# A change to a kernel

A Trainium2 kernel in Tile. Each change is traced through the code before it is run; then its result is given, and at the end why.

## The inputs

From the reference program:

~~~python
kernel_name = 'mk_gnn_ffn_d4_gnn_r16_bab3b4'
~~~

The reference program's inputs, by name, type and shape:

~~~text
x: float32 [625, 512]
src: int32 [20000]
dst: int32 [20000]
edge_attr_4: float32 [20000, 4]
edge_attr_8: float32 [20000, 8]
L0_gnn_W1: float32 [512, 512]
L0_gnn_b1: float32 [512]
L0_gnn_W2: float32 [512, 512]
L0_gnn_b2: float32 [512]
L0_ffn_Ws: float32 [512, 8]
L0_ffn_bs: float32 [8]
L0_ffn_W1: float32 [8, 512, 128]
L0_ffn_b1: float32 [8, 128]
L0_ffn_W2: float32 [8, 128, 512]
L0_ffn_b2: float32 [8, 512]
L1_gnn_W_up0: float32 [128, 128]
L1_gnn_W_up1: float32 [128, 128]
L1_gnn_W_mlp1: float32 [8, 64]
L1_gnn_W_mlp2: float32 [64, 64]
L1_gnn_W_mlp3: float32 [64, 64]
L1_gnn_W_mlp4: float32 [64, 512]
L1_gnn_W_out0: float32 [256, 128]
L1_gnn_W_out1: float32 [256, 128]
L1_ffn_W1: float32 [128, 512]
L1_ffn_b1: float32 [128]
L1_ffn_W2: float32 [128, 128]
L1_ffn_b2: float32 [128]
L1_ffn_W3: float32 [512, 128]
L1_ffn_b3: float32 [512]
L2_gnn_W: float32 [512, 1024]
L2_gnn_b: float32 [512]
L2_ffn_W_ih: float32 [4, 2048, 512]
L2_ffn_W_hh: float32 [4, 2048, 512]
L2_ffn_b_ih: float32 [4, 2048]
L2_ffn_b_hh: float32 [4, 2048]
L2_ffn_W_sel: float32 [4, 1536]
L2_ffn_b_sel: float32 [4]
L3_gnn_W_l: float32 [512, 512]
L3_gnn_b_l: float32 [512]
L3_gnn_W_r: float32 [512, 512]
L3_gnn_gamma: float32 [512]
L3_gnn_beta: float32 [512]
L3_ffn_w_q: float32 [512, 512]
L3_ffn_keys: float32 [8, 256, 2, 32]
L3_ffn_weight_down_embed: float32 [4096, 512]
L3_ffn_weight_up_embed: float32 [4096, 512]
~~~

## The kernel

This version passes the check below. Parts that the changes do not touch are left out, as marked.

~~~python
import math
from contextlib import ExitStack
import concourse.bass as bass
import concourse.tile as tile
from concourse import mybir
from concourse.bass import ds
from concourse.masks import make_identity
from concourse._compat import with_exitstack
F32 = mybir.dt.float32
BF16 = mybir.dt.bfloat16
F16 = mybir.dt.float16
I32 = mybir.dt.int32
# ... lines 13 to 18 left out
PE = mybir.EngineType.PE
DVE = mybir.EngineType.DVE
N = 625
# ... lines 22 to 28 left out
NG = EJ // EG
# ... lines 30 to 34 left out
def kernel_body(ctx: ExitStack, tc: tile.TileContext, a: dict, out: bass.AP):
    nc = tc.nc
    keep = ctx.enter_context(tc.tile_pool(name="keep", bufs=1))
    dram = ctx.enter_context(tc.tile_pool(name="dram", bufs=1, space=DRAM))
# ... lines 39 to 42 left out
    ident = keep.tile([128, 128], F32, name="ident")
    make_identity(nc, ident)
    ones = keep.tile([128, 128], F32, name="ones")
# ... lines 46 to 51 left out
    hall = adjm[:, 0:4 * N].rearrange("p (t b) -> p t b", b=4)
# ... lines 53 to 88 left out
    with tc.tile_pool(name="w0", bufs=1) as w0:
# ... lines 90 to 109 left out
        with tc.tile_pool(name="ab1", bufs=1) as ab1, tc.tile_pool(name="ab", bufs=4) as ab:
# ... lines 111 to 118 left out
            for o, w in HALVES:
                with tc.tile_pool(name="abps", bufs=1, space=PSUM) as abps:
                    acc = [abps.tile([P, w], F32, name=f"adj{i}") for i in range(NT)]
                    for j in range(EJ):
                        hs = ab.tile([P, N], F16, name="hs")
# ... lines 124 to 132 left out
        with tc.tile_pool(name="l0", bufs=1) as l0, tc.tile_pool(name="l0w", bufs=2) as l0w, \
                tc.tile_pool(name="l0ps", bufs=2, space=PSUM) as psum:
# ... lines 135 to 211 left out
    up = dram.tile([N, 512], F32, name="up")
    with tc.tile_pool(name="l1", bufs=1) as l1:
# ... lines 214 to 239 left out
        with tc.tile_pool(name="l1u", bufs=1) as l1u, tc.tile_pool(name="l1uw", bufs=2) as l1uw, \
                tc.tile_pool(name="l1ups", bufs=2, space=PSUM) as psum:
# ... lines 242 to 308 left out
        with tc.tile_pool(name="ed", bufs=1) as ed, \
# ... lines 310 to 324 left out
            with tc.tile_critical(), ExitStack() as sems:
                te, ac, ve, gp = nc.tensor, nc.scalar, nc.vector, nc.gpsimd
                h3w = h3T.rearrange("p g e -> p (g e)")
                def semaphore(name):
                    return sems.enter_context(nc.semaphore(f"l1_{name}"))
                def take(engine, sem, n):
                    engine.wait_ge(sem, n).then_inc(sem, -n)
                p2d_t, p2d_s, p2a, p2e, e2p, a2p, a2p_h, d2a, d2p, d2d, d2g, g2g, g2d_arm = (semaphore(n) for n in (
# ... lines 333 to 341 left out
                ve.sem_inc(d2g, EG)
                for v in range(EG):
                    gp.inc_swdge_sem([g2d[v]], [16], mode="add")
                for i in range(NT):
                    name, only, cur, end = loop(gp, "g", i)
                    nc.br(name, engines=only)
                    with nc.body(name, valid_engines=only):
                        j = gp.snap(cur, min_val=0, max_val=EJ - EG)
                        for v in range(EG):
                            gp.tensor_copy(who[:, v:v + 1], src_i[:, ds(j + v, 1)]).wait_op(
                                d2g, v + 1, "sem-ge").then_inc(g2g, 1)
                            take(gp, g2g, 1)
                            gp.inc_swdge_sem([g2d[v]], [16], mode="sub")
                            gp.sem_inc(g2d_arm, 1)
# ... lines 356 to 363 left out
                for i in range(NT):
                    name, only, cur, end = loop(ve, "d", i)
                    nc.br(name, engines=only)
                    with nc.body(name, valid_engines=only):
                        j = ve.snap(cur, min_val=0, max_val=EJ - EG)
                        for v in range(EG):
# ... lines 370 to 372 left out
                            ve.tensor_scalar(hot[b], nodes[:, tok(i)], dst_f[:, ds(j + v, 1)], None,
                                             ALU.is_equal).wait_op(p2d_s, v + 1, "sem-ge")
# ... lines 375 to 378 left out
                            ve.scalar_tensor_tensor(d2, se[v][:, 2, :], y[2], d1, ALU.mult,
                                                    ALU.add).wait_op(
                                d2d, 3 * v + 1, "sem-ge").then_inc(d2d, 1)
                            ve.tensor_tensor(
                                aw[b], tp[b][:, 0:256].rearrange("p (k v) -> p k v", k=2),
                                se[v][:, 0:1, :].to_broadcast([P, 2, 128]), ALU.mult).wait_op(
                                p2d_t, v + 1, "sem-ge").then_inc(d2a, 1)
                            ve.scalar_tensor_tensor(d3, se[v][:, 3, :], y[3], d2, ALU.mult,
                                                    ALU.add).wait_op(
                                d2d, 3 * v + 2, "sem-ge").then_inc(d2d, 1)
# ... lines 389 to 392 left out
                            ve.tensor_tensor(msg[b][1][:, 0, :], tp[b][:, 384:512], d3,
                                             ALU.mult).wait_op(
                                d2d, 3 * v + 3, "sem-ge").then_inc(d2p, 1)
# ... lines 396 to 402 left out
                ac.sem_inc(e2p, 2)
                for i in range(NT):
# ... lines 405 to 407 left out
                    with nc.body(name, valid_engines=only):
                        j = ac.snap(cur, min_val=0, max_val=EJ - EG)
                        for v in range(EG):
                            b = v % 2
                            if v == 0:
                                ac.copy(h3g, h3w[:, ds(ac.snap(cg, min_val=0,
                                                               max_val=(NG - 1) * 2 * P),
                                                       2 * P)]).then_inc(a2p_h, 1)
                            ac.wait_ge(p2a, v + 1)
                            for m in range(4):
                                last = ac.activation(msg[b][0][:, m, :], aw[b][:, min(m, 1), :],
                                                     AF.Copy, scale=ea4[:, m, ds(j + v, 1)])
                                if m == 0:
                                    last.wait_op(d2a, v + 1, "sem-ge")
# ... lines 422 to 428 left out
                    flat = [ms[k][:, i].rearrange("p m v -> p (m v)") for k in range(2)]
# ... lines 430 to 433 left out
                    ac.copy(flat[1][:, 128:512], acc[i % 2][1][:, 128:512]).then_inc(e2p, 1)
                def radial(v):
# ... lines 436 to 438 left out
                    if v == 0:
                        mm.wait_op(a2p_h, 1, "sem-ge")
                    mm.then_inc(p2d_t, 1)
                def sums(i, v, n):
                    for k in range(2):
# ... lines 444 to 446 left out
                        mm.wait_op(d2p if k else a2p, n, "sem-ge").then_inc(p2d_s if k else p2a, 1)
                te.sem_inc(p2d_s, 2)
                te.sem_inc(p2a, 2)
# ... lines 450 to 481 left out
        with tc.tile_pool(name="l1ow", bufs=2) as l1ow, \
                tc.tile_pool(name="l1ops", bufs=2, space=PSUM) as psum:
# ... lines 484 to 501 left out
    with tc.tile_pool(name="w2", bufs=1) as w2:
# ... lines 503 to 505 left out
        with tc.tile_pool(name="rk", bufs=1) as rk, tc.tile_pool(name="rkw", bufs=3) as rkw:
# ... lines 507 to 526 left out
            hs = rk.tile([128, N], F32, name="hs")
            layernorm(rkw, y0, x[0:1, 0:1, :], 1)
            with tc.tile_pool(name="rkps0", bufs=1, space=PSUM) as psum:
# ... lines 530 to 551 left out
            df, big = (rk.tile([128, steps], F32, name=n) for n in ("df", "big"))
            cnt = rk.tile([128, 1], F32, name="moved")
            flag = rk.tile([1, 1], I32, name="flag")
            with tc.tile_pool(name="rkps", bufs=1, space=PSUM) as psum:
# ... lines 556 to 558 left out
                with tc.tile_critical(), ExitStack() as sems:
                    te, ac, ve = nc.tensor, nc.scalar, nc.vector
                    three = [PE, mybir.EngineType.Activation, DVE]
                    class Channel:
                        def __init__(self, name, reader):
                            self.sem = sems.enter_context(nc.semaphore(name))
                            self.reader, self.n = reader, 0
                        def mark(self, ins):
                            ins.then_inc(self.sem, 1)
                            self.n += 1
                            return self, self.n
                    def after(ins, token):
                        return ins.wait_op(token[0].sem, token[1], "sem-ge") if token else ins
                    def wait(engine, token):
                        return engine.wait_ge(token[0].sem, token[1])
# ... lines 574 to 576 left out
                    a2p, p2a, p2d, d2a, a2d, d2p, d2d = channels
# ... lines 578 to 582 left out
                    with nc.body("rk_sweep", valid_engines=three):
                        ready = [None] * 3
                        for old, new in ((vs[0], vs[1]), (vs[1], vs[0])):
# ... lines 586 to 592 left out
                            for s in range(4):
# ... lines 594 to 623 left out
                                elif s == 3:
# ... lines 625 to 632 left out
                                    for ch in chunks:
# ... lines 634 to 637 left out
                                        ready[ch] = d2a.mark(wait(ve, t))
# ... lines 639 to 649 left out
                        d2p.mark(wait(ve, dd))
                        ready = d2a.mark(wait(ve, dd))
# ... lines 652 to 657 left out
            with tc.tile_pool(name="rkps2", bufs=2, space=PSUM) as psum:
# ... lines 659 to 674 left out
        with tc.tile_pool(name="l2", bufs=1) as l2, tc.tile_pool(name="l2w", bufs=2) as l2w, \
                tc.tile_pool(name="l2ps", bufs=2, space=PSUM) as psum:
# ... lines 677 to 697 left out
        with tc.tile_pool(name="gxk", bufs=1) as gxk:
            nT = gxk.tile([128, NC, N], F32, name="nT")
            with tc.tile_pool(name="gxn", bufs=1) as gxn, \
                    tc.tile_pool(name="gxps0", bufs=2, space=PSUM) as psum:
# ... lines 702 to 704 left out
            with tc.tile_pool(name="gxw", bufs=2) as gxw, \
                    tc.tile_pool(name="gxps", bufs=3, space=PSUM) as psum:
# ... lines 707 to 722 left out
                for cb in range(16):
# ... lines 724 to 728 left out
                    for b in range(4):
                        col = bi[:, cb * 4 + b:cb * 4 + b + 1]
                        for o, w in HALVES:
                            ps = psum.tile([128, w], F32, name="mm")
                            product(ps, [(wih[:, c, b * 128:(b + 1) * 128], nT[:, c, o:o + w])
                                         for c in range(NC)])
                            if o == 0:
                                nc.vector.tensor_scalar(go[:, o:o + w, b], ps, col, None, ALU.add)
# ... lines 737 to 743 stand in the diff
            nc.vector.memset(xr, 0.0)
            nc.sync.dma_start(xr[0:M], bass.AP(tensor=xl.tensor, offset=xl.offset + 8,
                                          ap=[[8 * LC, M], [1, 8 * LC]]))
            wsel = ls.tile([128, 8, 8], F32, name="wsel")
            nc.sync.dma_start(wsel, a["L2_ffn_W_selhc"])
# ... lines 749 to 758 stand in the diff
            nc.vector.memset(ff, 0.0)
            h = ls.tile([128, 4, M], F32, name="h")
            hm = ls.tile([128, 4, 4, M], F32, name="hm")
            col = {n: ls.tile([128, w], F32, name=n) for n, w in
# ... lines 763 to 765 left out
            mbx = ls.tile([128, 4, M], F32, name="mbx")
            hot_m = ls.tile([128, M], F32, name="hot_m")
            gm = ls.tile([128, 4, 4, 4, M], F32, name="gm")
            g2 = ls.tile([128, 2, 8 * M], F32, name="g2")
            gs = ls.tile([128, 16 * M], F32, name="gs")
# ... lines 771 to 795 stand in the diff
            px = psum.tile([128, 512], F32, name="px")
            for t in (pig, pf, po, px):
                nc.vector.memset(t, 0.0)
            zero = ls.tile([1, 512], BF16, name="zero")
            nc.vector.memset(zero, 0.0)
            g0 = ls.tile([128, 4, 4], F32, name="g0")
            nc.sync.dma_start(g0, gx[:, 0:4, 0, :])
            c0, h0 = ls.tile([128, 4], F32, name="c0"), ls.tile([128, 4], F32, name="h0")
            s3 = [ls.tile([128, 4], F32, name=f"s3{i}") for i in range(3)]
            nc.scalar.activation(s3[0], g0[:, 0, :], AF.Sigmoid)
            nc.scalar.activation(s3[1], g0[:, 1, :], AF.Tanh)
            nc.vector.tensor_tensor(c0, s3[0], s3[1], ALU.mult)
            nc.scalar.activation(s3[1], c0, AF.Tanh)
            nc.scalar.activation(s3[2], g0[:, 3, :], AF.Sigmoid)
            nc.vector.tensor_tensor(h0, s3[1], s3[2], ALU.mult)
            nc.vector.tensor_copy(hall[:, 0, :], h0)
            nc.vector.tensor_copy(cs, c0.unsqueeze(2).to_broadcast([128, 4, M]))
            nc.vector.tensor_copy(h, h0.unsqueeze(2).to_broadcast([128, 4, M]))
            with tc.tile_critical(), ExitStack() as sems:
                def semaphore(name):
                    return sems.enter_context(nc.semaphore(f"ls_{name}"))
                def take(engine, sem, n):
                    engine.wait_ge(sem, n).then_inc(sem, -n)
# ... lines 819 to 827 stand in the diff
                    if half == 0:
                        engine.br_eq(go_on, 0, on_true=end, on_false=second)
                    else:
                        engine.br_ne(go_on, 0, on_true=first, on_false=end)
                te = nc.tensor
                at, left, any_r, hot_r, go_on, test = (te.alloc_register(f"ls_{n}") for n in (
# ... lines 834 to 854 left out
                def logits(of_h):
# ... lines 856 to 858 left out
                    for k in range(4):
# ... lines 860 to 862 left out
                        if k == 0:
                            mm.wait_op(d2p_h if of_h else a2p, 1, "sem-ge")
                    return mm
                def new_hot(engine, hot, most, test):
                    engine.reg_mov(hot, 0)
                    for c, bit in ((1, 7), (2, 11), (3, 15)):
                        engine.reg_alu(test, most, bit, ALU.logical_shift_right)
                        engine.reg_alu(test, test, 1, ALU.bitwise_and)
# ... lines 871 to 877 stand in the diff
                    logits(False)
                    te.br("ls_h")
                with nc.body("ls_h", valid_engines=only):
# ... lines 881 to 883 left out
                    with nc.body(f"ls_go{c}", valid_engines=only):
                        te.br_eq(hot_r, c, on_true=f"ls_hot{c}", on_false=nxt)
                order = (2, 0, 3, 1)
# ... lines 887 to 894 stand in the diff
                        te.br_eq(any_r, none, on_true=f"ls_one{c}", on_false="ls_more")
                    with nc.body(f"ls_one{c}", valid_engines=only):
                        te.br(f"ls_rest{c}")
                with nc.body("ls_more", valid_engines=only):
                    others(True)
                    te.wait_ge(d2p_o, 1)
                    te.reg_alu(test, any_r, 15 << 4 * order[0], ALU.bitwise_and)
# ... lines 902 to 925 left out
                for c in (1, 0, 2, 3):
                    with nc.body(f"ls_rest{c}", valid_engines=only):
                        for dst, o in ((pf, 256), (po, 384)):
                            mms = gates(c, hm[:, c], dst, o, 128, range(4), True, True)
                            if o == 256:
                                mms[0].wait_op(d2p_o, 1, "sem-ge")
                            mms[-1].then_inc(p2d, 1)
                        te.br("ls_next")
                with nc.body("ls_next", valid_engines=only):
                    for sem in (d2p_h, d2p_m, d2p_f, d2p_o, a2p):
                        take(te, sem, 1)
                    te.reg_add(at, at, 8)
                    te.reg_add(left, left, -1)
                    te.br_eq(left, 1, on_true="ls_count", on_false="ls_near")
                with nc.body("ls_count", valid_engines=only):
# ... lines 941 to 946 stand in the diff
                    te.br_eq(left, 0, on_true="ls_chunk", on_false="ls_step")
                with nc.body("ls_chunk", valid_engines=only):
                    te.reg_mov(left, CH)
# ... lines 950 to 956 left out
                with nc.body("ls_mid", valid_engines=only):
                    logits(False)
                    te.reg_load(go_on, flag.bitcast(I32)).wait_op(d2p_h, 1, "sem-ge")
                    te.br_eq(go_on, 0, on_true="ls_end0", on_false="ls_h")
                with nc.body("ls_pass", valid_engines=only):
                    te.reg_mov(at, 0)
                    te.reg_load(go_on, flag.bitcast(I32)).wait_op(d2p_e, 1, "sem-ge")
                    take(te, d2p_e, 1)
# ... lines 965 to 967 left out
                    te.br("ls_end")
                with nc.body("ls_end1", valid_engines=only):
# ... lines 970 to 977 stand in the diff
                class Count:
                    n = 0
                def mark(ins):
                    ins.then_inc(d2d, 1)
                    Count.n += 1
                    return Count.n
                def after(ins, n, sem=None):
                    return ins.wait_op(sem or d2d, n, "sem-ge")
# ... lines 986 to 988 left out
                    return t.rearrange("p (g b r) -> p g b r", g=g, r=32)[:, :, :, 0:M]
                def hot_input(o, g):
                    r = ve.snap(ring_v, min_val=0, max_val=GW * 28 + 4 * (CH - 1)) + o * GW
                    return ringv[:, ds(r, g * GW)].rearrange(
                        "p (g m r b) -> p g r b m", g=g, m=M, b=4)[:, :, 0]
                for sem in (d2p_h, d2d, a2d):
                    ve.sem_inc(sem, 1)
# ... lines 996 to 1001 stand in the diff
                with nc.body("ls_v", valid_engines=only_v):
                    Count.n = 1
                    n = mark(after(ve.max(mx, pl), 1, p2d))
# ... lines 1005 to 1013 stand in the diff
                                     ALU.mult).then_inc(d2p_o, 1)
                    take(ve, g2d, 2)
                    n = mark(ve.tensor_copy(mbx, mb))
                    ve.wait_ge(d2d, n).then_inc(d2g, 1)
                    ve.reg_load(any_v, cells.bitcast(I32))
                    ve.br_eq(any_v, none, on_true="ls_va", on_false="ls_vo")
                    begun = Count.n
                def last_gates(f_input, o_input):
                    n = mark(after(ve.transpose(col["tf"], pf[:, 0:128]), 4, p2d))
                    after(ve.tensor_tensor(gv(col["gf"], 1), tv(col["tf"], 1), f_input(), ALU.add),
                          n).then_inc(d2a, 1)
                    mark(after(ve.tensor_tensor(cc[:, 2:8 * M + 1:2], col["si"], col["tg"],
                                                ALU.mult), 2, a2d))
                    n = mark(after(ve.transpose(col["to"], po[:, 0:128]), 5, p2d))
                    ve.wait_ge(d2d, n)
                    after(ve.tensor_tensor_scan(cc[:, 0:8 * M], ff, cc[:, 1:8 * M + 1], 0.0,
                                                ALU.mult, ALU.add), 3, a2d).then_inc(d2a, 1)
                    ve.tensor_tensor(gv(col["go"], 1), tv(col["to"], 1), o_input(),
                                     ALU.add).then_inc(d2a, 1)
                with nc.body("ls_va", valid_engines=only_v):
# ... lines 1034 to 1037 left out
                    ve.sem_inc(d2d, begun + 10 - Count.n)
                    ve.br("ls_vt")
                with nc.body("ls_vo", valid_engines=only_v):
                    Count.n = begun
                    mark(ve.tensor_copy(hot_m, mbx.rearrange("p c m -> p (c m)")[:, ds(ve.snap(
                        hot_v, min_val=0, max_val=3) * M, M)]))
# ... lines 1044 to 1049 left out
                    ve.wait_ge(d2d, n)
# ... lines 1051 to 1053 left out
                    n = mark(ve.transpose(col["txf"], px[:, 256:512]))
                    ve.wait_ge(g2d, 2)
                    u = mark(after(ve.tensor_tensor(
                        gv(col["uf"]), tv(col["txf"]), gv(gs[:, 8 * M:16 * M]), ALU.add), n))
                    ve.wait_ge(d2d, u)
                    last_gates(lambda: gv(col["uf"][:, 0:4 * M], 1),
                               lambda: gv(col["uf"][:, 4 * M:8 * M], 1))
                    take(ve, p2d_x, 1)
                    assert Count.n == begun + 10, Count.n - begun
                    ve.br("ls_vt")
# ... lines 1064 to 1071 stand in the diff
                    take(ve, p2d, 5)
                    take(ve, d2d, Count.n)
                    ve.reg_add(ring_v, ring_v, 4)
                    ve.reg_add(left_v, left_v, -1)
                    t = ve.snap(t_v, min_val=0, max_val=LC - 1)
                    ve.reg_add(t_v, t_v, 1)
                    ve.br_eq(left_v, 0, on_true="ls_vl", on_false="ls_vh")
                with nc.body("ls_vl", valid_engines=only_v):
                    take(ve, s2d_e, 1)
# ... lines 1081 to 1086 stand in the diff
                    ve.br_eq(left_v, 0, on_true="ls_chunk_v", on_false="ls_v")
                with nc.body("ls_chunk_v", valid_engines=only_v):
                    ve.wait_ge(d2d, 1).then_inc(d2a_e, 1)
                    for sem in (d2g_e, d2s_e):
                        ve.sem_inc(sem, 1)
                    ve.reg_load(on_v, flag.bitcast(I32))
                    ve.reg_mov(left_v, CH)
                    most_of(ve, any_v, any_v)
# ... lines 1095 to 1103 stand in the diff
                    ve.reg_alu(ring_v, half_v, 16 * GW, ALU.mult)
                    ve.reg_alu(any_v, hot_v, 4 * GW, ALU.mult)
                    ve.reg_add(ring_v, ring_v, any_v)
                    take(ve, filled_v, 1)
                    ve.br_eq(t_v, LC, on_true="ls_pass_v", on_false="ls_go_v")
                with nc.body("ls_pass_v", valid_engines=only_v):
# ... lines 1110 to 1116 stand in the diff
                        n = mark(ve.tensor_copy(state_of[:, :, 0:1], first.unsqueeze(2)))
# ... lines 1118 to 1141 stand in the diff
                            d2a, 4 * u + 1, "sem-ge")
                        ac.activation(col["tg"], col["gig"][:, 4 * M:8 * M], AF.Tanh).then_inc(
                            a2d, 1)
                        ac.activation(ff[:, 1:8 * M:2], col["gf"], AF.Sigmoid).wait_op(
                            d2a, 4 * u + 2, "sem-ge").then_inc(a2d, 1)
                        ac.activation(col["tc"], cc[:, 1:8 * M + 1:2], AF.Tanh).wait_op(
                            d2a, 4 * u + 3, "sem-ge").then_inc(a2p, 1)
                        ac.activation(col["so"], col["go"], AF.Sigmoid).wait_op(
# ... lines 1150 to 1172 stand in the diff
                    with nc.body(f"ls_g{half}", valid_engines=only_g):
                        take(gp, filled, 1)
                        n = 0
                        for u in range(CH):
                            for g in range(2):
                                for q in range(2):
                                    ins = gp.tensor_tensor(
# ... lines 1180 to 1182 left out
                                        mbx.unsqueeze(2).to_broadcast([128, 4, 4, M]),
                                        ALU.mult)
                                    ins.wait_op(d2g, u + 1, "sem-ge").then_inc(g2g, 1)
                                gv = gm[:, :, 2 * g:2 * g + 2].rearrange(
                                    "p c g b m -> p c (g b m)")
                                gp.tensor_tensor(g2, gv[:, 0:2], gv[:, 2:4], ALU.add).wait_op(
                                    g2g, n + 2, "sem-ge").then_inc(g2g, 1)
                                gp.tensor_tensor(
# ... lines 1191 to 1214 stand in the diff
                        take(gp, d2g_e, 1)
                        gp.reg_load(on_g, flag.bitcast(I32)).then_inc(g2d_e, 1)
                        back(gp, on_g, half, "ls_g0", "ls_g1", "ls_gend")
                nc.switch_bb("ls_gend")
                sy = nc.sync
                on_s, next_s = sy.alloc_register("ls_on_s"), sy.alloc_register("ls_next_s")
                only_s = [mybir.EngineType.SP]
                gxv = gx[:, :, 1:N, :].rearrange("p c (m r) b -> p c m (r b)", m=M)
                def fill(half, r):
                    for c in range(16):
                        sy.dma_start(ring[:, half, c].rearrange("p m r b -> p m (r b)"),
                                     gxv[:, c, :, ds(r, 4 * CH)]).then_inc(landed, 16)
                    take(sy, landed, 16 * 16)
                    sy.sem_inc(filled, 1)
                    sy.sem_inc(filled_v, 1)
                sy.sem_inc(s2d_e, 1)
# ... lines 1231 to 1234 left out
                for half in (1, 0):
# ... lines 1236 to 1242 left out
                    with nc.body(f"ls_sw{half}", valid_engines=only_s):
                        take(sy, freed, 1)
                        take(sy, d2s_e, 1)
                        sy.reg_load(on_s, flag.bitcast(I32)).then_inc(s2d_e, 1)
                        back(sy, on_s, 1 - half, "ls_s1", "ls_s0", "ls_send")
                nc.switch_bb("ls_send")
    with tc.tile_pool(name="l3", bufs=1) as l3:
# ... lines 1250 to 1264 left out
        with tc.tile_pool(name="l3g", bufs=1) as l3g, tc.tile_pool(name="l3w", bufs=2) as l3w, \
                tc.tile_pool(name="l3ps", bufs=2, space=PSUM) as psum:
# ... lines 1267 to 1311 left out
        with tc.tile_pool(name="pr", bufs=1) as pr, tc.tile_pool(name="prw", bufs=2) as prw, \
                tc.tile_pool(name="prps", bufs=2, space=PSUM) as psum:
# ... lines 1314 to 1325 left out
            for t in range(NT):
# ... lines 1327 to 1332 left out
                for h in range(8):
# ... lines 1334 to 1352 left out
                    flat = sc.rearrange("p i j -> p (i j)")
# ... lines 1354 to 1369 left out
                pm = psum.tile([128, 2, P], F32, name="tr")
# ... lines 1371 to 1427 left out
~~~

## The check

Each version is built for the chip and then run in the instruction-level simulator with its race detector on. The run must end, and the outputs must be finite and agree with the reference within bounds. A version can fail by a data race, a semaphore race, a deadlock, NaN or inf, wrong values, a read of memory that it has not written, or a refusal by the build. The simulator fills memory that was never written with NaN and refuses most reads of bytes that still belong to an earlier tile. Tile gives a tile its slot at its first write; tiles of one tag take their slots in the order in which the code first writes them, while other ready work may be reordered; a deadlock over slots is found when the kernel is built.

## Change 1, to the kernel above

~~~diff
--- before.py
+++ after.py
@@ -737,7 +737,8 @@
                             else:
                                 nc.scalar.activation(go[:, o:o + w, b], ps, AF.Identity, bias=col)
                     nc.scalar.dma_start(gx[:, cb], go)
-        M, LC, CH = 8, (N - 1) // 8, 6
+        M, CH = 13, 4
+        LC = (N - 1) // M
         with tc.tile_pool(name="ls", bufs=1) as ls, \
                 tc.tile_pool(name="lsps", bufs=1, space=PSUM) as psum:
             xr = ls.tile([128, 8 * LC], F32, name="xr")
@@ -749,10 +750,11 @@
             ringv = ls.tile([128, 128 * M * CH + 4 * CH], F32, name="ring")
             ring = ringv[:, 0:128 * M * CH].rearrange("p (h c m r b) -> p h c m r b", h=2, c=16,
                                                       m=M, b=4)
-            NS = 2 * (LC // CH)
+            NS = LC // CH
             seen = ls.tile([128, NS * 8 * M], F32, name="seen")
-            nc.vector.memset(seen[:, 0:NS * 4 * M], 1e18)
-            nc.vector.memset(seen[:, NS * 4 * M:NS * 8 * M], -1e18)
+            nc.vector.memset(seen, 1e6)
+            now = ls.tile([128, 8 * M], F32, name="now")
+            nc.vector.memset(now, 2e6)
             cc = ls.tile([128, 8 * M + 1], F32, name="cc")
             cs = cc[:, 1:8 * M + 1].rearrange("p (k m two) -> p k m two", k=4, two=2)[:, :, :, 0]
             ff = ls.tile([128, 8 * M], F32, name="ff")
@@ -771,25 +773,40 @@
             mx = ls.tile([M, 8], F32, name="mx")
             ix = ls.tile([M, 8], U32, name="ix")
             ix_f = ls.tile([M, 1], F32, name="ix_f")
-            md = ls.tile([M, 4, M], F32, name="md")
+            mdv = ls.tile([M, 5 * M + 1], F32, name="md")
+            md = mdv[:, 0:4 * M].rearrange("p (c m) -> p c m", m=M)
+            nc.vector.memset(mdv, 0.0)
+            nc.vector.tensor_copy(mdv[:, 4 * M:5 * M], ident[0:M, 0:M])
+            nc.vector.tensor_copy(mdv[:, 5 * M:5 * M + 1], ident[0:M, 0:1])
             cells = ls.tile([1, 1], F32, name="cells")
-            wj = ls.tile([1, 4, M], F32, name="wj")
-            wtab = ls.tile([1, 4, 4, M], F32, name="wtab")
-            for c in range(4):
-                nc.vector.memset(wtab[:, :, c], 16.0 ** c + 2.0 ** 20)
-            for c in range(4):
-                nc.vector.memset(wtab[:, c, c], 2.0 ** 20)
-            wc = ls.tile([1, 4, M], F32, name="wc")
-            nc.vector.tensor_copy(wc, wtab[:, 0])
+            W1 = 5 * M + 1
+            wj = ls.tile([1, W1], F32, name="wj")
+            wtab = ls.tile([1, 4 * W1], F32, name="wtab")
+            nc.vector.memset(wtab, 0.0)
+            for g in range(4):
+                for c in range(4):
+                    if c != g:
+                        o = g * W1 + c * M
+                        nc.vector.memset(wtab[:, o:o + M], 16.0 ** c)
+                nc.vector.memset(wtab[:, (g + 1) * W1 - 1:(g + 1) * W1], 2.0 ** 23)
+            wc = ls.tile([1, W1], F32, name="wc")
+            nc.vector.tensor_copy(wc, wtab[:, 0:W1])
             state = ls.tile([128, 2, 4, M], F32, name="state")
-            df, dq, ind = (ls.tile([128, 8 * M], F32, name=n) for n in ("df", "dq", "ind"))
+            df, dq, dr = (ls.tile([128, 8 * M], F32, name=n) for n in ("df", "dq", "dr"))
+            ind = ls.tile([128, M + 1], F32, name="ind")
+            nc.vector.memset(ind, 0.0)
+            awake = ls.tile([128, M], F32, name="awake")
+            nc.vector.memset(awake, 1.0)
             flag = ls.tile([1, 1], F32, name="flag")
             cell = ls.tile([M, 4, M], F32, name="cell")
             nc.gpsimd.iota(cell, pattern=[[1, 4], [0, M]], base=0, channel_multiplier=0,
                            allow_small_or_imprecise_dtypes=True)
             pl = psum.tile([M, 8], F32, name="pl")
-            mb = psum.tile([128, 4, M], F32, name="mb")
-            pcnt = psum.tile([1, 8 * M], F32, name="pcnt")
+            mbv = psum.tile([128, 5 * M + 1], F32, name="mb")
+            mb = mbv[:, 0:4 * M].rearrange("p (c m) -> p c m", m=M)
+            up = mbv[:, 4 * M:5 * M].bitcast(I32).unsqueeze(1).to_broadcast([128, 4, M])
+            pcnt = psum.tile([1, M + 1], F32, name="pcnt")
+            pm = psum.tile([M, 2], F32, name="pm")
             pig = psum.tile([128, 512], F32, name="pig")
             pf = psum.tile([128, 512], F32, name="pf")
             po = psum.tile([128, 512], F32, name="po")
@@ -819,9 +836,9 @@
                 p2d, d2a, a2d, d2d, a2p, d2g, g2d, g2g, p2d_x = (semaphore(n) for n in (
                     "p2d", "d2a", "a2d", "d2d", "a2p", "d2g", "g2d", "g2g", "p2d_x"))
                 d2p_h, d2p_m, d2p_f, d2p_o = (semaphore(f"d2p_{n}") for n in "hmfo")
-                d2p_e, d2a_e, d2g_e, d2s_e, s2d_e, g2d_e, a2d_e, a2g_e, a2a_e, g2p_e = (
+                d2p_e, d2a_e, d2g_e, d2s_e, s2d_e, g2d_e, a2d_e, a2g_e, a2a_e, g2p_e, g2a_e = (
                     semaphore(f"{n}_e") for n in ("d2p", "d2a", "d2g", "d2s", "s2d", "g2d", "a2d",
-                                                  "a2g", "a2a", "g2p"))
+                                                  "a2g", "a2a", "g2p", "g2a"))
                 freed, filled, filled_v, landed = (semaphore(n) for n in (
                     "freed", "filled", "filled_v", "landed"))
                 def back(engine, go_on, half, first, second, end):
@@ -871,7 +888,7 @@
                         engine.reg_alu(test, test, c, ALU.mult)
                         engine.reg_add(hot, hot, test)
                 def most_of(engine, most, cells_r):
-                    engine.reg_alu(most, cells_r, 0x3333, ALU.add)
+                    engine.reg_alu(most, cells_r, (7 - M // 2) * 0x1111, ALU.add)
                     engine.reg_alu(most, most, 0x8888, ALU.bitwise_and)
                 te.br_ne(left, 0, on_true="ls_step", on_false="ls_end")
                 with nc.body("ls_step", valid_engines=only):
@@ -887,8 +904,7 @@
                 for c in (1, 0, 2, 3):
                     with nc.body(f"ls_hot{c}", valid_engines=only):
                         gates(c, h, pig, 0, 256, (0, 1), True, False)
-                        te.matmul(mb.rearrange("p c m -> p (c m)"), ones[0:M, :],
-                                  md.rearrange("p c m -> p (c m)"), start=True, stop=True).wait_op(
+                        te.matmul(mbv, ones[0:M, :], mdv, start=True, stop=True).wait_op(
                             d2p_m, 1, "sem-ge").then_inc(p2d, 1)
                         gates(c, h, pig, 0, 256, (2, 3), True, True)[-1].then_inc(p2d, 1)
                         te.reg_load(any_r, cells.bitcast(I32)).wait_op(d2p_f, 1, "sem-ge")
@@ -941,6 +957,9 @@
                     te.wait_ge(g2p_e, 1)
                     te.matmul(pcnt, ones[:, 0:1], ind, start=True, stop=True).wait_op(
                         d2p_h, 1, "sem-ge")
+                    for i in range(2):
+                        te.matmul(pm[:, i:i + 1], ind[:, i:i + M], ones[:, 0:1], start=True,
+                                  stop=True)
                     take(te, g2p_e, 1)
                     te.br("ls_near")
                 with nc.body("ls_near", valid_engines=only):
@@ -970,8 +989,8 @@
                     te.br("ls_end")
                 nc.switch_bb("ls_end")
                 ve = nc.vector
-                hot_v, on_v, t_v, left_v, any_v, half_v, ring_v = (
-                    ve.alloc_register(f"ls_v{n}") for n in range(7))
+                hot_v, on_v, t_v, left_v, any_v, half_v, ring_v, own_v = (
+                    ve.alloc_register(f"ls_v{n}") for n in range(8))
                 only_v = [DVE]
                 hallv = hall[:, 1:N, :].rearrange("p (m r) b -> p r b m", m=M)
                 GW = M * CH * 4
@@ -996,6 +1015,7 @@
                 for r in (hot_v, t_v, half_v, ring_v):
                     ve.reg_mov(r, 0)
                 ve.reg_mov(on_v, 1)
+                ve.reg_mov(own_v, 1)
                 ve.reg_mov(left_v, CH)
                 take(ve, filled_v, 1)
                 ve.br_ne(on_v, 0, on_true="ls_v", on_false="ls_vend")
@@ -1005,9 +1025,9 @@
                     n = mark(after(ve.max_index(ix, mx, pl), n))
                     n = mark(after(ve.tensor_copy(ix_f, ix[:, 0:1]), n))
                     after(ve.scalar_tensor_tensor(
-                        md, cell, ix_f, ident[0:M, 0:M].unsqueeze(1).to_broadcast([M, 4, M]),
+                        md, cell, ix_f, mdv[:, 4 * M:5 * M].unsqueeze(1).to_broadcast([M, 4, M]),
                         ALU.is_equal, ALU.mult), n).then_inc(d2p_m, 1)
-                    after(ve.scalar_tensor_tensor(wj, mb[0:1], 1.0, wc, ALU.mult, ALU.mult,
+                    after(ve.scalar_tensor_tensor(wj, mbv[0:1], 1.0, wc, ALU.mult, ALU.mult,
                                                   accum_out=cells), 2, p2d).then_inc(d2p_f, 1)
                     ve.tensor_tensor(hm, h.unsqueeze(1).to_broadcast([128, 4, 4, M]),
                                      mb.unsqueeze(2).to_broadcast([128, 4, 4, M]),
@@ -1064,8 +1084,8 @@
                 flat = [col[q].rearrange("p (b m) -> p b m", m=M) for q in ("so", "tc")]
                 def new_h(t):
                     after(ve.tensor_tensor(h, *flat, ALU.mult), 1, a2d).then_inc(d2p_h, 1)
-                    return ve.tensor_tensor(
-                        hallv[:, ds(t, 1)].rearrange("p r b m -> p (r b) m"), *flat, ALU.mult)
+                    return after(ve.copy_predicated(
+                        hallv[:, ds(t, 1)].rearrange("p r b m -> p (r b) m"), up, h), 1, d2p_h)
                 with nc.body("ls_vt", valid_engines=only_v):
                     Count.n = begun + 10
                     take(ve, a2d, 3)
@@ -1081,6 +1101,12 @@
                     take(ve, g2d_e, 1)
                     take(ve, a2d_e, 1)
                     ve.tensor_reduce(flag, pcnt, AX.X, ALU.add)
+                    ve.scalar_tensor_tensor(
+                        mdv[:, 4 * M:5 * M],
+                        pm[:, ds(ve.snap(own_v, min_val=0, max_val=1), 1)].to_broadcast([M, M]),
+                        0.0, mdv[:, 4 * M:5 * M], ALU.is_gt, ALU.mult)
+                    ve.tensor_copy(awake, mbv[:, 4 * M:5 * M])
+                    ve.reg_mov(own_v, 1)
                     ve.br("ls_vh")
                 with nc.body("ls_vh", valid_engines=only_v):
                     new_h(t).then_inc(d2d, 1)
@@ -1095,9 +1121,7 @@
                     ve.br_eq(any_v, 0, on_true="ls_turn", on_false="ls_new_v")
                 with nc.body("ls_new_v", valid_engines=only_v):
                     new_hot(ve, hot_v, any_v, ring_v)
-                    ve.tensor_copy(wc.rearrange("p c m -> p (c m)"),
-                                   wtab.rearrange("p g c m -> p (g c m)")[:, ds(ve.snap(
-                                       hot_v, min_val=0, max_val=3) * (4 * M), 4 * M)])
+                    ve.tensor_copy(wc, wtab[:, ds(ve.snap(hot_v, min_val=0, max_val=3) * W1, W1)])
                     ve.br("ls_turn")
                 with nc.body("ls_turn", valid_engines=only_v):
                     ve.reg_alu(half_v, half_v, 1, ALU.bitwise_xor)
@@ -1110,7 +1134,8 @@
                     ve.wait_ge(a2d_e, 1)
                     Count.n = 1
                     for i, state_of in enumerate((h, cs)):
-                        n = mark(ve.tensor_copy(state[:, i], state_of))
+                        n = mark(ve.copy_predicated(state[:, i], up, state_of))
+                    n = mark(ve.tensor_copy(mdv[:, 4 * M:5 * M], ident[0:M, 0:M]))
                     ve.wait_ge(d2d, n)
                     for i, (state_of, first) in enumerate(((h, h0), (cs, c0))):
                         mark(ve.tensor_copy(state_of[:, :, 1:M], state[:, i, :, 0:M - 1]))
@@ -1118,24 +1143,18 @@
                     ve.wait_ge(d2d, n).then_inc(d2p_e, 1)
                     ve.sem_inc(d2d, 1 - n)
                     ve.reg_mov(t_v, 0)
+                    ve.reg_mov(own_v, 0)
                     ve.br("ls_go_v")
                 with nc.body("ls_go_v", valid_engines=only_v):
                     ve.br_ne(on_v, 0, on_true="ls_v", on_false="ls_vend")
                 nc.switch_bb("ls_vend")
                 ac = nc.scalar
-                on_a, s_a, less_a = (ac.alloc_register(f"ls_a{n}") for n in range(3))
+                on_a = ac.alloc_register("ls_on_a")
                 only_a = [mybir.EngineType.Activation]
                 ac.sem_inc(a2p, 1)
                 ac.sem_inc(a2d_e, 1)
                 ac.sem_inc(a2g_e, 1)
-                ac.reg_mov(s_a, 0)
                 nc.br("ls_a", engines=only_a)
-                def turn(engine, s_r, less):
-                    engine.reg_add(s_r, s_r, 8 * M)
-                    engine.reg_alu(less, s_r, NS * 8 * M, ALU.is_lt)
-                    engine.reg_alu(s_r, s_r, less, ALU.mult)
-                def place(engine, s_r):
-                    return ds(engine.snap(s_r, min_val=0, max_val=(NS - 1) * 8 * M), 8 * M)
                 with nc.body("ls_a", valid_engines=only_a):
                     for u in range(CH):
                         ac.activation(col["si"], col["gig"][:, 0:4 * M], AF.Sigmoid).wait_op(
@@ -1150,23 +1169,22 @@
                             d2a, 4 * u + 4, "sem-ge").then_inc(a2d, 1)
                     take(ac, d2a, 4 * CH)
                     take(ac, d2a_e, 1)
-                    now = seen[:, place(ac, s_a)].rearrange("p (s k m) -> p s k m", s=2, m=M)
-                    ac.activation(now[:, 0], h, AF.Identity)
-                    ac.activation(now[:, 1], cs, AF.Identity).then_inc(a2a_e, 1)
+                    take(ac, g2a_e, 1)
+                    nv = now.rearrange("p (s k m) -> p s k m", s=2, m=M)
+                    ac.activation(nv[:, 0], h, AF.Identity)
+                    ac.activation(nv[:, 1], cs, AF.Identity).then_inc(a2a_e, 1)
                     ac.wait_ge(a2a_e, 1).then_inc(a2g_e, 1)
                     ac.sem_inc(a2d_e, 1)
                     take(ac, a2a_e, 1)
-                    turn(ac, s_a, less_a)
                     ac.reg_load(on_a, flag.bitcast(I32))
                     ac.br_ne(on_a, 0, on_true="ls_a", on_false="ls_aend")
                 nc.switch_bb("ls_aend")
                 gp = nc.gpsimd
-                on_g, s_g, o_g, less_g = (gp.alloc_register(f"ls_g{n}") for n in range(4))
+                on_g, s_g, less_g = (gp.alloc_register(f"ls_g{n}") for n in range(3))
                 only_g = [mybir.EngineType.Pool]
                 gp.sem_inc(g2d, 2)
                 gp.sem_inc(g2d_e, 1)
                 gp.reg_mov(s_g, (NS - 1) * 8 * M)
-                gp.reg_mov(o_g, (NS // 2 - 1) * 8 * M)
                 gp.reg_mov(on_g, 1)
                 gp.br_ne(on_g, 0, on_true="ls_g0", on_false="ls_gend")
                 for half in range(2):
@@ -1191,24 +1209,42 @@
                                     gs[:, g * 8 * M:(g + 1) * 8 * M], g2[:, 0], g2[:, 1],
                                     ALU.add).wait_op(g2g, n + 3, "sem-ge").then_inc(g2d, 1)
                                 n += 3
+                            old = seen[:, ds(gp.snap(s_g, min_val=0, max_val=(NS - 1) * 8 * M),
+                                             8 * M)] if u < 2 else None
+                            def tt(out, x, y, op, m=None):
+                                ins = gp.tensor_tensor(out, x, y, op)
+                                if m is not None:
+                                    ins.wait_op(g2g, m, "sem-ge")
+                                ins.then_inc(g2g, 1)
+                            awk = awake.unsqueeze(1).to_broadcast([128, 8, M])
                             if u == 0:
                                 take(gp, a2g_e, 1)
-                                now = seen[:, place(gp, s_g)]
-                                gp.tensor_tensor(df, now, seen[:, place(gp, o_g)],
-                                                 ALU.subtract).then_inc(g2g, 1)
-                                gp.tensor_tensor(dq, now, now, ALU.mult).then_inc(g2g, 1)
+                                tt(df, now, old, ALU.subtract)
+                                tt(dq, now, now, ALU.mult)
                                 gp.tensor_scalar(dq, dq, 2.0 ** -41, 2.0 ** -41, ALU.mult,
                                                  ALU.add).wait_op(g2g, n + 2, "sem-ge").then_inc(
                                     g2g, 1)
-                                gp.tensor_tensor(df, df, df, ALU.mult).then_inc(g2g, 1)
-                                gp.tensor_tensor(df, df, dq, ALU.subtract).wait_op(
-                                    g2g, n + 4, "sem-ge").then_inc(g2g, 1)
-                                gp.tensor_scalar(ind, df, 0.0, None, ALU.is_gt).wait_op(
+                                tt(df, df, df, ALU.mult)
+                                tt(df, df, dq, ALU.subtract, n + 4)
+                                gp.tensor_scalar(dq, df, 0.0, None, ALU.is_gt).wait_op(
                                     g2g, n + 5, "sem-ge").then_inc(g2g, 1)
-                                n += 6
+                                for i, w in enumerate((4 * M, 2 * M, M)):
+                                    tt(dq[:, 0:w], dq[:, 0:w], dq[:, w:2 * w], ALU.add, n + 6 + i)
+                                tt(ind[:, 1:M + 1], dq[:, 0:M], awake, ALU.mult, n + 9)
+                                n += 10
                                 gp.wait_ge(g2g, n).then_inc(g2p_e, 1)
-                                for r in (s_g, o_g):
-                                    turn(gp, r, less_g)
+                            if u == 1:
+                                dr3, old3, now3 = (t.rearrange("p (k m) -> p k m", m=M) for t in (
+                                    dr, old, now))
+                                tt(dr3, old3, awk, ALU.mult)
+                                tt(old, old, dr, ALU.subtract, n + 1)
+                                tt(dr3, now3, awk, ALU.mult, n + 2)
+                                tt(old, old, dr, ALU.add, n + 3)
+                                n += 4
+                                gp.wait_ge(g2g, n).then_inc(g2a_e, 1)
+                                gp.reg_add(s_g, s_g, 8 * M)
+                                gp.reg_alu(less_g, s_g, NS * 8 * M, ALU.is_lt)
+                                gp.reg_alu(s_g, s_g, less_g, ALU.mult)
                         gp.wait_ge(g2g, n).then_inc(g2g, -n)
                         gp.sem_inc(freed, 1)
                         take(gp, d2g, CH)
~~~

### Trace

**Step 1. The hunks, in order.**
- Sizes: `M, CH = 13, 4`, `LC` = 624 // 13 = 48.
- `NS` = 12, `seen` is [128, 1248] filled with 1e6, and new `now` [128, 104] holds 2e6.
- `md` becomes a view of `mdv` [13, 66]. `wtab`/`wc` become flat with `W1` = 66. `ind` is [128, 14]; `dr` and `awake` are new. `mbv` is [128, 66], `up` is an int32 view of its columns 52..64, `pcnt` is [1, 14], and `pm` [13, 2] is a new PSUM tile.
- New semaphore `g2a_e`; the constant in `most_of` changes.
- PE: one matmul over `mdv`, two extra matmuls into `pm`.
- Vector: register `own_v`, `copy_predicated` in `new_h` and in `ls_pass_v`, an awake update in `ls_vl`, a new `wc` copy.
- Scalar: takes `g2a_e`, writes `now`. Pool: new blocks at u = 0 and u = 1.

**Step 2. Do the sizes fit together?** `xr[0:13]` reads 13 rows of 384 from offset 8, which is 4992 = 624 · 8 elements. One pass is 12 chunks of 4, and the two ring halves still alternate. The ring view takes 128 · 52 = 6656 of 6672 columns. The gate views use blocks with `r=32`, and 13 fits.

**Step 3. PSUM space.** The tiles are `pl`, `mb`, `pcnt`, `pm`, `pig`, `pf`, `po` and `px`: eight tiles padded to one bank each, which is eight banks. The earlier PSUM pools in view are closed by indentation. It fits exactly.

**Step 4. Is the packed count still exact?** Column 65 of `mdv` is `ident[0:M, 0:1]`, whose column sum is 1, and its weight is 2^23. The old weights gave 8 · 2^20, the same base. The largest count is 13 · 4096 = 53248, below 2^23. Columns 52..64 have weight 0. In `most_of`, 7 − 6 = 1 is added, so bit 3 of a nibble means a count of at least 7; 13 + 1 = 14 does not carry. The base has no low 16 bits. Exact.

**Step 5. Pool counts.** The two groups leave n = 6. At u = 0, `df` and `dq` make 8, the scale waits 8 and makes 9, the square makes 10, the subtraction waits 10 and makes 11, `is_gt` waits 11 and makes 12. The halvings wait 12, 13, 14; `ind` waits 15 and makes 16, and `n += 10` gives 16. Widths 52, 26, 13 fold the 104 columns by chain. At u = 1 the waits n+1, n+2, n+3 cover each use of `dr` and `old`, and `n += 4` matches.

**Step 6. Who orders `now` and `awake`?** Scalar takes `g2a_e`, which Pool raises after its u = 1 block, so `now` is rewritten only after Pool has read it. Pool takes `a2g_e` before the next read; its initial count is 1, so there is no cycle. Vector rewrites `awake` in `ls_vl`. By then its step 3 has taken the `g2d` pair of Pool's u = 2, which Pool issues after waiting for the whole u = 1 block. Pool's next reads follow a fresh `d2g`. Both are ordered.

**Step 7. Does sleeping keep the values right?** On the first trip `now` = 2e6 against 1e6, so everything differs and slot 11 becomes 2e6. Chunk 1 compares `now` with slot 0. In the first pass no chain matches, so all stay awake. In later passes an equal boundary state gives `ind` = 0, and the chain sleeps from the second chunk after it. After a pass `own_v` = 0 selects `ind[:, 0:13]`, the preceding chain, with constant 0 for chain 0. Sleeping chains compute finite discarded values; `hall`, `state` and `seen` keep their old ones. Flag 0 means that all chain ends are unchanged.

**Step 8. `pm` and `mbv`.** The `pm` matmuls follow `pcnt`, before the last step's matmuls, whose `p2d` Vector consumes before `ls_vl`. The second `start=True` clears bits, not column 0's data, as the Trainium skill's PSUM page states. Each Vector operation reads one PSUM tensor. `mbv` is rewritten only after `d2p_m`, which follows a `d2d` wait of at least 2 and so includes the predicated copy's increment.

**Step 9. The new wait in `new_h`.** The writer is `ve.tensor_tensor(h, ...)...then_inc(d2p_h, 1)`. The reader is `after(ve.copy_predicated(..., up, h), 1, d2p_h)`. The old second operation read `flat`, not `h`, so it needed no such wait. Does count 1 prove that this `h` has landed?

`d2p_h` starts at 1 through `ve.sem_inc(sem, 1)`. PE removes that count in `ls_next` with `take(te, sem, 1)`, after issuing the gates of `pf` and `po`. In step 0 the value is 1 while the gates run. The last gate's completion raises `p2d` to 5. Vector transposes `po`, Scalar computes `so`, and Vector issues `h`. None of those waits depends on the take in `ls_next`: the `p2d` increment sits on `mms[-1]`, which precedes it.

If the take is late, `d2p_h` is still 1 from the old increment when the predicated copy reaches its wait. The wait passes before `h` completes. If the take is early, the value is 0 and only the new increment satisfies it. So two increments can meet one wait, and a decrement on PE is unordered with a wait on Vector. The same happens at every step, since each step's `h` leaves a 1 that PE takes in the following one.

**Step 10. Could another line order that take?** `take(ve, a2d, 3)` and the wait on `a2d` come from Scalar, whose inputs come from Vector. `take(ve, p2d, 5)` covers the gates only. PE's next increment to Vector after the take is `p2d` of the following step, too late. The lines of `ls_vt` are printed and contain no such wait. In-order issue does not replace it: the Trainium skill's Vector page says that a same-engine read after write can be stale without a semaphore. The suspicion stands.

**Step 11. Remaining places.** In `ls_pass_v`, n runs 1, 2, 3, 4 before the wait, then is reset by `1 - n`. `state` is first written under a mask, with all chains awake after pass one, so every element gets a value. `hall` lies on `adjm`; the lines that fill that are left out. `mdv` is rewritten after PE has read it, and `d2p_m` guards the next read.

**Step 12. Weighing.** The arithmetic, counts and space close. The open fault is the Vector wait on `d2p_h`, a semaphore that PE drains with no order towards that wait; it is present from the first step. Its consequence on an unlucky schedule is a stale `h` in `hall`, but the unordered semaphore comes first. In ordinary timing the take is early, so values might look right; a detector that follows ordering should refuse it. The forecast is a semaphore race.

Verdict before the run: it fails with a semaphore race (chance of passing: 36 in 100).

### Result

The version failed with a semaphore race.

~~~text
SemaphoreRace: DVE (I-7215) waits for semaphore $133 ls_d2p_h >= 1 but is not ordered after PE (I-7082) (decremented it to 0), which can make it false again: on hardware the wait may pass before that, after it, or never.
~~~

## Trying a fix

Step 9 found it: the copy's `ls_d2p_h >= 1` meets PE's unordered take. This repair lets Vector prove `h` written through a semaphore drained only by Vector. `d2d` is zero after `take(ve, d2d, Count.n)`, so it can serve. No other printed Vector wait uses a `d2p` semaphore.

~~~diff
--- before.py
+++ after.py
@@ -1084,7 +1084,9 @@
                 flat = [col[q].rearrange("p (b m) -> p b m", m=M) for q in ("so", "tc")]
                 def new_h(t):
-                    after(ve.tensor_tensor(h, *flat, ALU.mult), 1, a2d).then_inc(d2p_h, 1)
-                    return after(ve.copy_predicated(
-                        hallv[:, ds(t, 1)].rearrange("p r b m -> p (r b) m"), up, h), 1, d2p_h)
+                    after(ve.tensor_tensor(h, *flat, ALU.mult), 1, a2d).then_inc(d2d, 1)
+                    ve.wait_ge(d2d, 1).then_inc(d2p_h, 1)
+                    take(ve, d2d, 1)
+                    return ve.copy_predicated(
+                        hallv[:, ds(t, 1)].rearrange("p r b m -> p (r b) m"), up, h)
                 with nc.body("ls_vt", valid_engines=only_v):
                     Count.n = begun + 10
~~~

The write of `h` raises `d2d` from 0 to 1. Vector waits for it, passes one count to `d2p_h`, and takes `d2d` back to 0 before the predicated copy. The copy restores the base of 1, so `Count.n` and all later waits keep their numbers, and PE still sees one `d2p_h` per step. The remaining risk is a fault hidden so far, in the masked writes or the sleeping logic. Chance of passing: 73 in 100.

The patched version passed the check.

The run confirms the order through `d2d` and the final values in the simulator; the patched version was not run on a chip. It cures the fault: `h` and the predicated copy keep their order, and all of the change stays. What it gives up is small: `d2p_h` is now raised after a Vector wait rather than by the writer of `h` itself. No other printed place needs mending.

## Why change 1 failed

The rule is the message's: a decrement that can make a wait false must be ordered with that wait. Before the change, the printed waits on `d2p_h` were all on PE, the engine that also takes it, so PE's program order protected them. The added Vector wait left that protection.

On a chip, a late take would let the copy start with `h` unfinished, a hazard which the Trainium skill's Vector page measured. Whether the take is ever that late is not run, so harm is unclear.

The trace in hindsight. The deciding work is step 9, with step 10 closing the alternatives; the conclusions of both hold, and the message bears them out. One clause of step 10 is too narrow: `take(ve, p2d, 5)` does not cover the gates only, since the `mbv` matmul raises `p2d` too, but that matmul also stands before the take. Recounted against the code: 12 chunks of 4, ring 6656 of 6672 columns, eight PSUM tiles, Pool counts 6 to 16, largest packed count 53248. Step 11 left the contents of `hall` to left-out lines; the patched version passed without a read of unwritten memory, on the inputs of the check. The statement in step 12 that the take is early in ordinary timing is a guess, and the runs leave it unsettled.

To carry over. When a change adds a wait on an existing semaphore, find who decrements that semaphore and whether each decrement that can make the wait false is ordered before or after the new wait. A handshake count that another engine takes cannot serve the producer as its own completion signal without such an order.
